# A change to a kernel

A Trainium2 kernel in raw Bass. Each change is traced through the code before it is run; then its result is given, and at the end why.

## The inputs

From the reference program:

~~~python
kernel_name = 'mk_seq_postln_d1_jaxref_r8_d1e1ea'
~~~

The reference program's inputs, by name, type and shape:

~~~text
L0_attn_x: float32 [2, 1024, 256]
L0_attn_wq_w: float32 [256, 256]
L0_attn_wq_b: float32 [256]
L0_attn_wk_w: float32 [64, 256]
L0_attn_wk_b: float32 [64]
L0_attn_wv_w: float32 [64, 256]
L0_attn_wv_b: float32 [64]
L0_attn_cp_w: float32 [256, 256]
L0_attn_cp_b: float32 [256]
L0_ffn_gate_w: float32 [16, 256]
L0_ffn_gate_b: float32 [16]
L0_ffn_w1_shared: float32 [256, 176]
L0_ffn_w2_shared: float32 [176, 256]
L0_ffn_w3_shared: float32 [256, 176]
L0_ffn_w1_routed: float32 [16, 256, 176]
L0_ffn_w2_routed: float32 [16, 176, 256]
L0_ffn_w3_routed: float32 [16, 256, 176]
~~~

## The kernel

This version passes the check below. Parts that the changes do not touch are left out, as marked.

~~~python
from contextlib import ExitStack
import concourse.bass as bass
import numpy as np
from concourse import mybir
F32 = mybir.dt.float32
F32R = mybir.dt.float32r
BF16 = mybir.dt.bfloat16
U16 = mybir.dt.uint16
U32 = mybir.dt.uint32
ALU = mybir.AluOpType
ACT = mybir.ActivationFunctionType
AX_X = mybir.AxisListType.X
P = 128
B, T, C = 2, 1024, 256
NH, G = 16, 4
# ... lines 16 to 18 left out
KC = C // P
TT = T // P
HALF = 512
NHALF = T // HALF
TH = HALF // P
NE, HID, TOPK = 16, 176, 4
# ... lines 25 to 39 left out
assert NHALF * NKV == TT
# ... lines 41 to 43 left out
NT = B * TT
NX = NE + 1
KA, KB, KB2 = P, HID - P, 64
REG = B * T + P
META = 3 * TOPK
ROW = C + META
# ... lines 50 to 63 stand in the diff
    if q:
        return [(i, (h,), c, HALF, c0) for i in range(TH, TT) for h in range(G) for c0, c in ((0, HALF), (HALF, (i + 1) * P - HALF))]
    units = [(0, (0, 1, 2, 3), P, P, 0)] + [(1, (h, h + 1), 2 * P, 2 * P, 0) for h in (0, 2)]
    units += [(i, (h,), (i + 1) * P, HALF, 0) for i in (2, 3) for h in range(G)]
# ... lines 68 to 80 left out
        for lag, name in ((0, "yT"), (1, "cp"), (2, "ln"), (3, "x1T")):
# ... lines 82 to 85 left out
S_KINDS = ("proj", "v", "smax", "norm", "cp", "gate", "rank", "list")
T_KINDS = ("wT", "xT", "st", "mrow", "yT", "x1T")
# ... lines 88 to 106 left out
    if kind in ("st", "pv"):
# ... lines 108 to 117 left out
    after = {("wA", 0, 3): [("evac", 0)]}
# ... lines 119 to 135 left out
        kind = item[0]
# ... lines 137 to 208 left out
        if kind in S_KINDS and len(rings["S"]) >= 4:
            at_ = max(at_, rings["S"][-4])
        if kind in T_KINDS and len(rings["T"]) >= 3:
# ... lines 212 to 217 left out
        kind = item[0]
        if kind in ("split", "evac", "ln"):
# ... lines 220 to 222 left out
        if kind in ("kload", "qload"):
# ... lines 224 to 226 left out
        kind = item[0]
# ... lines 228 to 236 left out
        if kind in T_KINDS:
            rings["T"].append(end + HOP)
        if kind in S_KINDS:
            rings["S"].append(end + HOP)
        end += HOP
        if kind in ("split", "cp") or kind == "st" and item[3] == G - 1 and exp_steps(HEADGROUPS[item[1]][1])[item[2]][2]:
# ... lines 243 to 250 left out
        elif kind in ("kload", "qload"):
# ... lines 252 to 256 left out
        elif kind in ("ln", "gate"):
# ... lines 258 to 263 left out
        at_, item = scatters.pop(0)
# ... lines 265 to 334 left out
        item = streams[rank][at[rank]]
# ... lines 336 to 347 left out
        for item in seq[state[2]:]:
# ... lines 349 to 351 left out
        for to, v in zip((background, parts, lows, scatters), state[5]):
# ... lines 353 to 377 left out
LASTU = [("wU", s) for s in range(10, NX)]
def rows_steps():
# ... lines 380 to 386 stand in the diff
    return steps
# ... lines 388 to 394 stand in the diff
    return {item: n + 1 for n, item in enumerate(i for i in SEQ + LATE if i[0] in kinds)}
S_NO, T_NO = count(*S_KINDS), count(*T_KINDS)
LAST_NORM = [i for i in SEQ if i[0] == "norm"][-1]
BEFORE_LATE = {"S": sum(i[0] in S_KINDS for i in SEQ), "T": sum(i[0] in T_KINDS for i in SEQ)}
PV_NO, EVAC_NO = count("pv"), count("evac")
# ... lines 400 to 407 stand in the diff
QAT = (1, 2, 0)
BOUNDED = "counted on the chip from 16 experts and 80 tiles"
WORDER = [i[1:] for i in SEQ if i[0] == "wsplit"]
AORDER = [u for u in WORDER if u[0] != "wB"]
BORDER = [u for u in WORDER if u[0] == "wB"]
def attention_moe(nc, x, wq_w, wq_b, wk_w, wk_b, wv_w, wv_b, cp_w, cp_b, gate_w, gate_b,
# ... lines 414 to 418 left out
    with ctx:
        def sem(name):
            return ctx.enter_context(nc.semaphore(name))
        def pb(name, shape, dt=F32, stack=ctx):
            return stack.enter_context(nc.psum_tensor(name, shape, dt))
        place = [BASE]
        def sb(name, shape, dt=F32):
            width = 2 if dt is BF16 else 4
            size = -(-int(np.prod(shape[1:])) * width // 32) * 32
            t = nc.alloc_sbuf_tensor_at(name, shape, dt, offset=place[0])
            place[0] += size
            assert place[0] <= TOP, name
            return t
        ident = sb("ident", [P, P])
# ... lines 433 to 440 left out
        gwT = sb("gwT", [P, KC, NE])
# ... lines 442 to 449 left out
        lg = sb("lg", [P, TH, NE])
# ... lines 451 to 471 left out
        st1 = sb("st1", [P, 6])
        mv1 = sb("mv1", [P, 3, 2])
        ve1 = sb("ve1", [P, 3, 1])
        rs1 = sb("rs1", [P, 3, 1])
# ... lines 476 to 479 left out
        st2 = sb("st2", [P, 2, 6])
        mv2 = sb("mv2", [P, NSHP, 2, 2])
        ve2 = sb("ve2", [P, NSHP, 2])
        rs2 = sb("rs2", [P, NSHP, 2])
        sh2 = sb("sh2", [P, NSHP, 2])
        work = place[0]
        xh = sb("xh", [P, 2, 2, KC, P], F32R)
        xl = sb("xl", [P, 2, 2, KC, P], F32R)
        h1 = sb("h1", [P, 2, HID])
        z = sb("z", [P, 2, HID])
        t_ = sb("t", [P, 2, HID])
# ... lines 491 to 500 stand in the diff
        wB = sb("wB", [P, NX, C], F32R)
        wU = sb("wU", [P, NX, 2, KC, 2 * HID], F32R)
        place[0] = at_wA
        wA_raw = sb("wA_raw", [P, NX, 2, C])
        wB_raw = sb("wB_raw", [P, NX, C])
        wU_raw = sb("wU_raw", [P, NX, 2, KC, 2 * HID])
        weights_end = place[0]
        xs = sb("xs", [P, NXS, 2, ROW])
        ys = sb("ys", [P, NYS, 2, C])
        moe_end = place[0]
        place[0] = weights_end - NX * 2 * KC * 2 * HID * 4 + 2 * KC * 2 * HID * 4
        y4 = sb("y4", [P, NT, TOPK, C])
        assert place[0] <= weights_end
        place[0] = weights
# ... lines 515 to 533 left out
        V = [sb("V0", [P, TT, NKV, 2 * HD])]
        wU_at = weights + NX * C * 4
        slot = 2 * KC * 2 * HID * 4
        place[0] = wU_at + 9 * slot - 2 * G * HALF * 2 - KC * 3 * T * 2
        qp = sb("qp", [P, KC, 3, T], BF16)
# ... lines 539 to 555 stand in the diff
        psH = pb("psH", [P, 2, HALF], F32, moe)
        psG = pb("psG", [P, 2, 2, P], F32, moe)
        psR2 = pb("psR2", [P, HALF], F32, moe)
        psY = pb("psY", [P, 2, HALF], F32, moe)
# ... lines 560 to 571 left out
        s_ones = [sem(f"s_ones{b}") for b in range(B)]
        s_x = [[sem(f"s_xload{b}_{h}") for h in range(NHALF)] for b in range(B)]
        s_S = sem("s_S")
        s_Sfree = sem("s_Sfree")
        s_T = sem("s_T")
        s_Tfree = sem("s_Tfree")
# ... lines 578 to 580 left out
        s_kload = [[sem(f"s_kload{b}_{h}") for h in range(NHALF)] for b in range(B)]
# ... lines 582 to 586 left out
        s_pv = sem("s_pv")
        s_evac = sem("s_evac")
        s_var = sem("s_var")
# ... lines 590 to 595 stand in the diff
        s_scat = [sem(f"s_scat{i}") for i in range(GROUPS)]
        s_dve = sem("s_dve")
        s_pool = sem("s_pool")
        s_w = {u: sem("s_wld_" + "_".join(map(str, u))) for u in WORDER + LASTU}
        s_whi = sem("s_whi")
        s_wlo = sem("s_wlo")
        s_whi2 = sem("s_whi2")
        s_wlo2 = sem("s_wlo2")
        s_wlob = sem("s_wlob")
# ... lines 605 to 609 left out
        s_xs = [sem(f"s_xs{i}") for i in range(NXS)]
# ... lines 611 to 617 left out
        s_g = sem("s_g")
# ... lines 619 to 622 left out
        s_y0 = sem("s_y0")
        s_y1 = sem("s_y1")
        s_sel = sem("s_sel")
        s_ysc = [sem(f"s_ysc{i}") for i in range(NYS)]
# ... lines 627 to 632 stand in the diff
        s_rstd2 = sem("s_rstd2")
        s_norm2 = sem("s_norm2")
        s_out = sem("s_out")
        block = ctx.enter_context(nc.Block())
        x1 = x1row[:, :, 0:C]
        ID, WT, DT = slice(C, C + TOPK), slice(C + TOPK, C + 2 * TOPK), slice(C + 2 * TOPK, ROW)
        def tile_of(b, i):
            return b * TT + i
        def shared(m):
            return m < EARLY or m >= EARLY + NRP
        def shared_pair(m):
# ... lines 644 to 651 stand in the diff
                return [a[:, u[1]:u[2], n, :] for a, n in ((wA, 0), (wA, 1), (wA_raw, 1))]
            return [a[:, u[1], n, :, :] for a, n in ((wU, 0), (wU, 1), (wU_raw, 1))]
        def loads_of(u):
            return {"wA": 2 if u[1] == 0 else 1, "wB": 4 if u[1] == 0 else 2, "wU": 2}[u[0]]
        @block.sync
        def _(sp):
            def xload(b, half):
                t0 = b * T + half * HALF
                i0 = b * TT + half * TH
# ... lines 661 to 684 left out
            def load_weights(u):
                s = s_w[u]
                if u[0] == "wU":
                    e = u[1]
                    for n, (rt, shd) in enumerate(((w1_routed, w1_shared), (w3_routed, w3_shared))):
                        src = rt[e - 1] if e else shd
                        sp.dma_start(wU_raw[:, e, 1, :, n * HID:(n + 1) * HID],
                                     src.rearrange("(k p) h -> p k h", p=P)).then_inc(s, 16)
                    return
                lo, hi = u[1:]
                if u[0] == "wA":
                    parts = [(wA_raw[:, :, 1, :], slice(0, KA))]
                else:
                    parts = [(wB_raw[0:KB, :, :], slice(KA, HID)), (wB_raw[KB2:KB2 + KB, :, :], slice(KA, HID))]
                for to, rows in parts:
                    if lo == 0:
                        sp.dma_start(to[:, 0, :], w2_shared[rows, :]).then_inc(s, 16)
                    e0 = max(lo, 1)
                    sp.dma_start(to[:, e0:hi, :],
                                 w2_routed[e0 - 1:hi - 1, rows, :].rearrange("e h d -> h e d")).then_inc(s, 16)
# ... lines 705 to 721 left out
            def run(item):
                kind = item[0]
                if kind == "kload":
                    _, b, half = item
                    for part in range(3):
                        keys_part(b, half, part)
                        if (b, half) == (0, 0):
                            queries_part(0, part)
                elif kind == "qload":
                    s = item[1]
                    if s >= NSLOT:
                        last = 2 * (s - NSLOT) + 1
                        sp.wait_ge(s_T, T_NO[("st", last, len(exp_steps(HEADGROUPS[last][1])) - 1, G - 1)])
                    if s:
                        for part in range(3):
                            queries_part(s, part)
                    if s == 0:
                        xload(1, 0)
                        xload(1, 1)
                    if s == 3:
                        sp.wait_ge(s_const, CONSTS)
                        sp.dma_start(xs_dram[NE * REG:NE * REG + NE * P, :].rearrange("(m p) c -> p m c", p=P),
                                     padrow[:, :].unsqueeze(1).to_broadcast([P, NE, ROW])).then_inc(s_pad, 16)
                elif kind == "mrow":
                    k = item[1]
                    sp.wait_ge(s_Tfree, T_NO[item])
                    g = HEADGROUPS[k][2]
                    sp.dma_start(QS[ROWS:QROWS, QAT[(k // 2) % NSLOT], g % 2 * G:(g % 2 + 1) * G, :]
                                 .rearrange("s h (i t) -> s (h i) t", t=P), MT[:, :]).then_inc(s_mrow, 16)
                elif kind == "wload":
                    freed(item[1:])
                    load_weights(item[1:])
# ... lines 754 to 763 stand in the diff
                    sp.wait_ge(s_bi, 1)
                _, rows = nc.values_load_multi_w_load_instructions(
                    BI[0:1, e0:e0 + 2], engines=(mybir.EngineType.SP,), min_val=0, max_val=NX * REG - P,
# ... lines 767 to 778 stand in the diff
                    sp.wait_ge(s_pad, 16 * NX)
                if n % 2 == 0:
# ... lines 781 to 783 left out
                if n >= NXS:
                    sp.wait_ge(s_xT, EARLY + n - NXS + 1)
# ... lines 786 to 793 stand in the diff
            y4_rows = y4_dram.rearrange("(i p k) c -> p i (k c)", p=P, k=TOPK)
            for n in range(NSHP):
                for i, s in ((2 * n, s_y4a[n]), (2 * n + 1, s_y4b[n])):
                    sp.dma_start(y4[:, i, :, :].rearrange("p k c -> p (k c)"), y4_rows[:, i, :]).then_inc(s, 16)
            for n in range(NSHP):
                sp.wait_ge(s_norm2, 2 * (n + 1))
                sp.dma_start(out[2 * n * P:2 * (n + 1) * P, :].rearrange("(i p) c -> p i c", p=P),
                             x1[:, 2 * n:2 * n + 2, :]).then_inc(s_out, 16)
            sp.wait_ge(s_out, 16 * NSHP)
        @block.gpsimd
        def _(pool):
            chain = [0]
            def link(ins):
                chain[0] += 1
                ins.then_inc(s_pool, 1)
                pool.wait_ge(s_pool, chain[0])
# ... lines 810 to 845 left out
            def run(item):
                kind = item[0]
                if kind == "split":
                    _, b, m, half = item
                    n = PROJ_NO[("proj", b, m, half)] - 1
                    rows = KVW if m == 0 else P
                    part = (kp if m == 0 else qp[:, m - 1, :, :])[:, :, half * HALF:(half + 1) * HALF]
                    pool.wait_ge(s_part2, n + 1)
                    nc.gpsimd.tensor_tensor(part[:, 2, :], rest[0:rows, n % NREST, :], part[:, 1, :], ALU.subtract).then_inc(s_part3, 1)
                elif kind == "norm":
                    b, i = divmod(item[1], NHALF * NKV)
                    if item[1] == 0:
                        pool.wait_ge(s_wload2, 16 * WLOADS2)
                    if i == 0:
                        pool.wait_ge(s_T, T_NO[("xT", b, KC - 1, NHALF - 1)])
                    row = x1[:, tile_of(b, i), :]
                    nc.gpsimd.tensor_tensor(row, row, cpb_b[:, :], ALU.add).then_inc(s_res, 1)
                elif item in SEL_NO:
                    _, k, n, _ = item
                    pool.wait_ge(s_Tfree, T_NO[item])
                    blk = prob[:, (PV_NO[("pv", k, n)] - 1) % NPROB, :, 0:P]
                    nc.gpsimd.affine_select(out=blk, in_=blk, compare_op=ALU.is_ge, fill=0.0, base=0,
                                            pattern=[[0, G], [1, P]], channel_multiplier=-1).then_inc(s_diag, 1)
                elif kind == "cp":
                    n = CP_NO[item] - 1
                    pool.wait_ge(s_var, n + 1)
                    nc.gpsimd.tensor_tensor(rs1[:, n % 3, :], ve1[:, n % 3, :], eps_pow[:, 0:1], ALU.pow).then_inc(s_rs1, 1)
                    pool.wait_ge(s_rs1, n + 1)
                    nc.gpsimd.tensor_scalar(sh1[:, n % 3, :], mv1[:, n % 3, 0:1], rs1[:, n % 3, 0:1], -1.0,
                                            ALU.mult, ALU.mult).then_inc(s_rstd, 1)
                elif kind == "wzero":
                    pool.wait_ge(s_part3, len(PROJ_NO))
                    pool.wait_ge(s_Sfree, max(S_NO[("v", B - 1)], S_NO[("proj", B - 1, KC, 1)]))
                    nc.gpsimd.memset(wB_raw[:, :, :], 0.0).then_inc(s_wzero, 1)
                elif kind == "wsplit":
                    u = item[1:]
                    if u[0] == "wB":
                        return
                    pool.wait_ge(s_whi, WORDER.index(u) + 1)
                    hi, lo, raw = weight_part(u)
                    nc.gpsimd.tensor_tensor(lo, raw, hi.bitcast(F32), ALU.subtract).then_inc(s_wlo, 1)
                elif kind == "scat":
                    scatter_rows(*item[1:])
            for item in SEQ:
# ... lines 890 to 897 stand in the diff
                    pool.wait_ge(s, EARLY + n + 1)
                    nc.gpsimd.indirect_dma_start(
                        y4_dram, bass.IndirectOffsetOnAxis(ap=dst[:, n % NSEL, t:t + 1], axis=0),
                        ys[:, n % NYS, t, :], None, bounds_check=FAR - 1, oob_is_err=False).then_inc(s_ysc[n % NYS], 16)
            for n in range(NSCAT):
                scatter_rows(B - 1, NHALF - 1, n)
            for n in range(NRP):
# ... lines 905 to 913 stand in the diff
                act.dma_start(bq_n[:, m:m + 1], wq_b[m * P:(m + 1) * P].rearrange("(p a) -> p a", a=1)).then_inc(s_wk, 16)
            act.dma_start(wk_n[:, :], wk_w).then_inc(s_wk, 16)
# ... lines 916 to 918 left out
            def run(item):
                kind = item[0]
                if kind in T_KINDS:
                    ps = psR2 if item in LATE else psT[:, (T_NO[item] - 1) % 3, :]
                if kind == "st":
# ... lines 924 to 928 left out
                    act.wait_ge(s_T, T_NO[item])
                    nc.scalar.activation(prob[:, step % NPROB, h, 0:HALF - c0], ps[:, 0:HALF - c0], ACT.Exp).then_inc(s_Tfree, 1)
                elif kind == "evac":
                    k = item[1]
                    if k >= 2:
                        act.wait_ge(s_S, S_NO[("norm", k - 2)])
                    act.wait_ge(s_pv, PV_NO[("pv", k, len(exp_steps(HEADGROUPS[k][1])) - 1)])
                    nc.scalar.copy(O[:, k % 2, :], psO[:, :]).then_inc(s_evac, 1)
                elif kind == "wT":
                    act.wait_ge(s_T, T_NO[item])
                    if item[1] == 0:
                        nc.scalar.copy(wqT[:, :, :], ps.rearrange("p (k o) -> p k o", k=KC)).then_inc(s_Tfree, 1)
                    elif item[1] == 1:
                        o = KC * KVW
                        nc.scalar.copy(wkT[:, :, :], ps[:, 0:o].rearrange("p (k o) -> p k o", k=KC)).then_inc(s_bias, 1)
                        nc.scalar.copy(bq[:, :], ps[:, o:o + KC]).then_inc(s_bias, 1)
# ... lines 945 to 952 left out
                elif kind == "xT":
                    _, b, k, half = item
                    if b and (k, half) == (0, 0):
                        act.wait_ge(s_S, max(S_NO[("v", b - 1)], S_NO[("proj", b - 1, KC, 1)]))
                    act.wait_ge(s_T, T_NO[item])
                    nc.scalar.copy(xT[:, k, half * HALF:(half + 1) * HALF], ps).then_inc(s_Tfree, 1)
                elif kind == "proj":
# ... lines 960 to 969 left out
                    act.wait_ge(s_S, S_NO[item])
                    nc.scalar.activation(part[:, 0, :], psS[0:rows, (S_NO[item] - 1) % 4, 0:HALF], ACT.Identity,
                                         bias=bias).then_inc(s_part1, 1)
                elif kind == "split":
# ... lines 974 to 977 left out
                    act.wait_ge(s_Sfree, S_NO[("proj", b, m, half)])
                    nc.scalar.copy(part[:, 1, :], rest[0:rows, n % NREST, :]).then_inc(s_part2, 1)
                elif kind == "yT":
                    act.wait_ge(s_T, T_NO[item])
                    nc.scalar.copy(yT[:, item[2] % 2, :, :], ps[:, 0:C].rearrange("p (k t) -> p k t", k=KC)).then_inc(s_Tfree, 1)
                elif kind == "ln":
# ... lines 984 to 990 stand in the diff
                    if k:
                        act.wait_ge(s_mrow, 16 * k)
                    act.wait_ge(s_T, T_NO[item])
                    nc.scalar.copy(MT[:, :], ps[0:MROWS * G * TH, :].bitcast(BF16)[:, 0:P]).then_inc(s_Tfree, 1)
# ... lines 995 to 1005 stand in the diff
                    nc.scalar.activation(lg[:, :, :], lg[:, :, :], ACT.Tanh, scale=0.5).then_inc(s_th, 1)
                elif kind == "wsplit":
                    u = item[1:]
                    act.wait_ge(s_w[u], 16 * loads_of(u))
                    if u[0] == "wB":
                        if u[1]:
                            act.wait_ge(s_wlob, BORDER.index(u))
                        nc.scalar.copy(wBt[KB2:P, 0:u[2] - u[1], :], wB_raw[KB2:P, u[1]:u[2], :])
                        nc.scalar.copy(wB[0:KB2, u[1]:u[2], :], wB_raw[0:KB2, u[1]:u[2], :]).then_inc(s_whi, 1)
                    else:
                        hi, lo, raw = weight_part(u)
                        nc.scalar.copy(hi, raw).then_inc(s_whi, 1)
            for item in SEQ:
                run(item)
            def split_rows(m):
# ... lines 1021 to 1023 left out
                nc.scalar.copy(xh[:, m % 2, :, :, :], psX[:, :, :, :]).then_inc(s_xh, 1)
            def first_hidden(m):
# ... lines 1026 to 1029 left out
                nc.scalar.copy(h1[:, :, :], psH[:, :, 0:HID]).then_inc(s_h1, 1)
            def tanh(m):
                if m:
                    act.wait_ge(s_g, m)
                if shared(m):
                    act.wait_ge(s_h1, m + 1)
                    src = h1
                else:
                    act.wait_ge(s_z, m + 1)
                    src = z
# ... lines 1040 to 1045 left out
            def scaled(m):
# ... lines 1047 to 1053 left out
                for t, done in enumerate((s_y0, s_y1)):
                    nc.scalar.activation(ys[:, n % NYS, t, :], psY[:, t, 0:C], ACT.Identity,
                                         scale=sel[:, n % NSEL, t, 0:1]).then_inc(done, 1)
            act.wait_ge(s_pv, len(PV_NO))
            for i in range(-2, NPAIR + 2):
# ... lines 1059 to 1074 left out
                for u in LAST_AT.get(i, ()):
                    act.wait_ge(s_w[u], 32)
                    hi, lo, raw = weight_part(u)
                    nc.scalar.copy(hi, raw).then_inc(s_whi2, 1)
            for n in range(NSHP):
                act.wait_ge(s_shift, n + 1)
                for t in range(2):
                    row = x1[:, 2 * n + t, :]
# ... lines 1083 to 1085 left out
        def _(dve):
            chain = [0]
            def link(ins):
                chain[0] += 1
                ins.then_inc(s_dve, 1)
                dve.wait_ge(s_dve, chain[0])
# ... lines 1092 to 1108 left out
            def run(item):
# ... lines 1110 to 1134 left out
                elif kind == "v":
                    b = item[1]
                    nc.vector.tensor_tensor(V[b][:, :, :, 0:HD], ps[:, 0:HALF].rearrange("p (i v d) -> p i v d", i=TT, v=NKV),
                                            bv_b[:, :].rearrange("p (v d) -> p v d", v=NKV).unsqueeze(1)
                                            .to_broadcast([P, TT, NKV, HD]), ALU.add).then_inc(s_Sfree, 1)
                elif kind == "smax":
# ... lines 1141 to 1145 left out
                    src = ps[:, 0:len(heads) * dist].rearrange("p (h n) -> p h n", h=len(heads))[:, :, 0:cols]
                    nc.vector.tensor_reduce(out=MX[:, c0 // HALF, heads[0]:heads[-1] + 1, i - TH * q], in_=src, op=ALU.max,
                                            axis=AX_X).then_inc(s_Sfree, 1)
                    if n == len(max_units(q)) - 1:
                        dve.wait_ge(s_Sfree, S_NO[item])
# ... lines 1151 to 1154 left out
                        nc.vector.scalar_tensor_tensor(out=M2[:, 1, :], in0=mx, scalar=-1.0, in1=M2[:, 0, :],
                                                       op0=ALU.mult, op1=ALU.subtract).then_inc(s_m2, 1)
                elif kind == "norm":
                    k = item[1]
                    b, q, g = HEADGROUPS[k]
                    if g == 0 and k >= 2 * NKV:
                        dve.wait_ge(s_T, T_NO[("yT", b - 1, q * TH + TH - 1)])
                    if k:
                        dve.wait_ge(s_Sfree, S_NO[("norm", k - 1)])
                    ps = ps[:, 0:HALF].rearrange("p (i h w) -> p i h w", i=TH, h=G)
                    rc4 = rc[:, :].rearrange("p (i h a) -> p i h a", i=TH, a=1)
                    link(nc.vector.reciprocal(rc4, ps[:, :, :, HD:HD + 1]))
                    nc.vector.tensor_tensor(y[q][:, :, g * KVW:(g + 1) * KVW].rearrange("p i (h d) -> p i h d", h=G),
                                            ps[:, :, :, 0:HD], rc4.to_broadcast([P, TH, G, HD]), ALU.mult).then_inc(s_Sfree, 1)
# ... lines 1169 to 1184 stand in the diff
                    t0 = tile_of(b, q * TH)
                    tiles = slice(t0, t0 + TH)
                    dve.wait_ge(s_th, h + 1)
                    link(nc.vector.scalar_tensor_tensor(
                        out=lg[:, :, :], in0=lg[:, :, :], scalar=0.5,
                        in1=gb_b[:, :].unsqueeze(1).to_broadcast([P, TH, NE]), op0=ALU.mult, op1=ALU.add))
                    for i in range(TH):
                        last = nc.vector.max(out=top[:, i, :], in_=lg[:, i, :])
# ... lines 1193 to 1208 left out
                elif kind == "rank":
# ... lines 1210 to 1213 left out
                    nc.vector.tensor_tensor(base[:, :], ps[:, TH * NE:TH * NE + NE], base[:, :], ALU.add).then_inc(s_Sfree, 1)
# ... lines 1215 to 1270 left out
            def low_rows(m):
                dve.wait_ge(s_xh, m + 1)
                nc.vector.tensor_tensor(xl[:, m % 2, :, :, :], psX[:, :, :, :], xh[:, m % 2, :, :, :].bitcast(F32),
                                        ALU.subtract).then_inc(s_xl, 1)
            def product(m):
                dve.wait_ge(s_h1, m + 1)
                if m:
                    dve.wait_ge(s_g, m)
                nc.vector.tensor_tensor(z[:, :, :], h1[:, :, :], psH[:, :, HID:2 * HID], ALU.mult).then_inc(s_z, 1)
            def gated(m):
                dve.wait_ge(s_tanh, m + 1)
                dve.wait_ge(s_z, m + 1)
                if m:
# ... lines 1284 to 1295 stand in the diff
                                        ALU.subtract).then_inc(s_gl, 1)
            def match(n):
                j = n % NSEL
                dve.wait_ge(s_xs[n % NXS], 32 * (n // NXS + 1))
                if n >= NSEL:
                    dve.wait_ge(s_y0, EARLY + n - NSEL + 1)
                    dve.wait_ge(s_y1, EARLY + n - NSEL + 1)
                    dve.wait_ge(s_ysc[n % NYS], 32 * ((n - NSEL) // NYS + 1))
                for t in range(2):
                    row = xs[:, n % NXS, t, :]
# ... lines 1306 to 1311 left out
                nc.vector.tensor_scalar(dst[:, j, :], sel[:, j, :, 1], float(FAR), None, ALU.add).then_inc(s_sel, 1)
            def scaled(m):
# ... lines 1314 to 1320 left out
                for t, s in enumerate((s_y0, s_y1)):
                    row = x1[:, 2 * n + t, :]
                    nc.vector.scalar_tensor_tensor(out=row, in0=psY[:, t, 0:C], scalar=0.5, in1=row,
                                                   op0=ALU.mult, op1=ALU.add).then_inc(s, 1)
            for i in range(-2, NPAIR + 2):
# ... lines 1326 to 1329 left out
                if i + 2 < NPAIR:
                    low_rows(i + 2)
                    if not shared(i + 2):
                        if 2 * (i + 2 - EARLY) in (0, NFULL):
                            dve.wait_ge(s_Sfree, S_NO[("list", int(i + 2 > EARLY))])
                        match(i + 2 - EARLY)
                if 0 <= i + 1 < NPAIR:
                    product(i + 1)
                for item in late(i, 0):
                    run(item)
                if 0 <= i < NPAIR:
                    low_gated(i)
                for item in late(i, 1):
# ... lines 1343 to 1365 stand in the diff
                link(last)
                nc.vector.tensor_scalar(ve2[:, n, :], mv2[:, n, :, 1], EPS, None, ALU.add).then_inc(s_var2, 1)
            def shifts(n):
                dve.wait_ge(s_rstd2, n + 1)
                nc.vector.scalar_tensor_tensor(out=sh2[:, n, :], in0=mv2[:, n, :, 0], scalar=-1.0, in1=rs2[:, n, :],
                                               op0=ALU.mult, op1=ALU.mult).then_inc(s_shift, 1)
            dve.wait_ge(s_y0, NPAIR)
            dve.wait_ge(s_y1, NPAIR)
            for n in range(NSHP):
# ... lines 1375 to 1377 left out
            shifts(NSHP - 1)
        @block.tensor
        def _(pe):
            mm = nc.tensor.matmul
            pe.wait_ge(s_const, 6)
# ... lines 1383 to 1388 stand in the diff
                    ps = psR if kind in S_KINDS else psR2
                    if kind in S_KINDS:
                        pe.wait_ge(s_Sfree, S_NO[item] - 1)
                    else:
                        pe.wait_ge(s_Tfree, T_NO[item] - 1)
                elif kind in S_KINDS:
                    if S_NO[item] > 4:
                        pe.wait_ge(s_Sfree, S_NO[item] - 4)
                    ps = psS[:, (S_NO[item] - 1) % 4, :]
                elif kind in T_KINDS:
                    if T_NO[item] > 3:
                        pe.wait_ge(s_Tfree, T_NO[item] - 3)
                    ps = psT[:, (T_NO[item] - 1) % 3, :]
                if kind == "st":
# ... lines 1403 to 1407 left out
                    mm(ps[:, 0:HALF - c0], KS[b][:, g, j * P:(j + 1) * P],
                       QS[:, QAT[(k // 2) % NSLOT], g % 2 * G + h, c0:HALF], start=True, stop=True).then_inc(s_T, 1)
# ... lines 1410 to 1487 left out
                elif kind == "proj":
# ... lines 1489 to 1495 left out
                    last.then_inc(s_S, 1)
                elif kind == "v":
                    pe.wait_ge(s_Tfree, T_NO[("xT", item[1], KC - 1, NHALF - 1)])
                    if item[1] == 0:
                        pe.wait_ge(s_Tfree, T_NO[("wT", 2)])
# ... lines 1501 to 1504 left out
                    last.then_inc(s_S, 1)
                elif kind == "yT":
                    _, b, i = item
                    k = (b * NHALF + i // TH) * NKV + NKV - 1
                    pe.wait_ge(s_Sfree, S_NO[("norm", k)])
# ... lines 1510 to 1512 left out
                elif kind == "cp":
                    _, b, i = item
                    pe.wait_ge(s_Tfree, max(T_NO[("yT", b, i)], T_NO[("wT", 3)]))
                    for k in range(KC):
                        last = mm(ps[:, 0:C], yT[:, i % 2, k, :], cpT[:, k, :], start=(k == 0), stop=(k == KC - 1))
                    last.then_inc(s_S, 1)
                elif kind == "x1T":
                    _, b, i = item
                    n = LN_NO[("ln", b, i)] - 1
                    pe.wait_ge(s_x1, n + 1)
                    for k in range(KC):
                        last = nc.tensor.transpose(ps[:, k * P:(k + 1) * P], x1[:, tile_of(b, i), k * P:(k + 1) * P], ident[:, :])
                    last.then_inc(s_T, 1)
# ... lines 1526 to 1536 stand in the diff
                    flat = pick[:, :, :].rearrange("p i e -> p (i e)")
                    w = TH * NE
                    mm(ps[:, 0:w], tri_b[:, :], flat, start=True, stop=False)
                    for i in range(1, TH):
                        mm(ps[:, i * NE:w], ones_b[:, :], flat[:, 0:w - i * NE], start=False, stop=(i == TH - 1))
                    for i in range(TH):
                        last = mm(ps[:, w:w + NE], ones_b[:, :], pick[:, i, :], start=(i == 0), stop=(i == TH - 1))
                    last.then_inc(s_S, 1)
                elif kind == "list":
# ... lines 1546 to 1548 left out
                    last.then_inc(s_S, 1)
# ... lines 1550 to 1553 left out
            for item in SEQ:
                if item == LAST_NORM:
                    pe.wait_ge(s_Tfree, BEFORE_LATE["T"])
# ... lines 1557 to 1559 left out
            pe.wait_ge(s_Sfree, BEFORE_LATE["S"])
            pe.wait_ge(s_evac, NK)
            experts = {}
            def rows_back(m):
                if m:
                    pe.wait_ge(s_xl, m)
                if shared(m):
                    pe.wait_ge(s_x1, NT if m >= EARLY else 2 * EARLY)
                    n = shared_pair(m)
                    src = x1row[:, 2 * n:2 * n + 2, :]
                else:
                    n = m - EARLY
                    pe.wait_ge(s_xs[n % NXS], 32 * (n // NXS + 1))
                    src = xs[:, n % NXS, :, :]
# ... lines 1574 to 1614 left out
            def down(m):
                pe.wait_ge(s_gl, m + 1)
                if m:
                    pe.wait_ge(s_y0, m)
                    pe.wait_ge(s_y1, m)
# ... lines 1620 to 1628 left out
            for i in range(-2, NPAIR + 1):
                if i + 2 < NPAIR:
                    rows_back(i + 2)
                if 0 <= i + 1 < NPAIR:
                    up(i + 1)
                for item in late(i, 0):
                    run(item)
                if i in (-2, -1):
                    keep_warm(2)
                if 0 <= i < NPAIR:
                    gated_back(i)
                if i - 1 >= 0:
# ... lines 1641 to 1654 stand in the diff
_INS = ['L0_attn_x', 'L0_attn_wq_w', 'L0_attn_wq_b', 'L0_attn_wk_w', 'L0_attn_wk_b', 'L0_attn_wv_w', 'L0_attn_wv_b',
        'L0_attn_cp_w', 'L0_attn_cp_b', 'L0_ffn_gate_w', 'L0_ffn_gate_b', 'L0_ffn_w1_shared', 'L0_ffn_w2_shared',
        'L0_ffn_w3_shared', 'L0_ffn_w1_routed', 'L0_ffn_w2_routed', 'L0_ffn_w3_routed']
def shape_constants():
    half = HD // 2
    theta = 1.0 / 10000.0 ** (np.arange(half, dtype=np.float32) * 2.0 / HD)
    def rotation(heads, per, scale):
# ... lines 1662 to 1674 left out
def kernel(**inputs):
# ... lines 1676 to 1681 left out
    for name, a in [(n, _np.ascontiguousarray(inputs[n])) for n in _INS] + shape_constants():
# ... lines 1683 to 1685 left out
        args.append(nc.dram_tensor(f"in_{name}_dram", a.shape, _mybir.dt.from_np(a.dtype), kind="ExternalInput").ap())
    args.append(nc.dram_tensor("out_0_dram", (B * T, C), _mybir.dt.float32, kind="ExternalOutput").ap())
# ... lines 1688 to 1690 left out
~~~

## The check

Each version is built for the chip and then run in the instruction-level simulator with its race detector on. The run must end, and the outputs must be finite and agree with the reference within bounds. A version can fail by a data race, a semaphore race, a deadlock, NaN or inf, wrong values, a read of memory that it has not written, or a refusal by the build. The simulator fills memory that was never written with NaN and refuses most reads of bytes that still belong to an earlier tile.

## Change 1, to the kernel above

~~~diff
--- before.py
+++ after.py
@@ -50,14 +50,19 @@
 NTILE = 2 * -(-(B * T * TOPK // P + NE) // 2)
 NRP = NTILE // 2
 NSHP = NT // 2
-EARLY = NSHP - TH // 2
+EARLY = 4
 NFULL = ((GROUPS - 1) * HALF * TOPK - NE * (P - 1)) // P // 4 * 4
 NPAIR = NRP + NSHP
 LASTR = EARLY + NRP - 1
-SUMS = [(n, t) for n in range(NSHP) for t in ((1, 0) if n in (3, 6) else (1,))]
+ADDER = (("pool", "pool"), ("pe", "pe"), ("pool", "dve"), ("pe", "pool"), ("dve", "pe"), ("pool", "pe"), ("dve", "pe"), ("dve", "pe"))
+SUMS = [(n, t) for n in range(NSHP) for t in range(2) if ADDER[n][t] == "pe"]
+FIRST_LATE = [s for s in SUMS if s[0] >= 2][0]
+POOLED = [(n, t) for n in range(NSHP) for t in range(2) if ADDER[n][t] == "pool"]
+POWS_AFTER = {(2, 0): (0,), (3, 1): (1,), (5, 0): (2, 3, 4)}
 FAR = B * T * TOPK
 NXS, NYS, NSEL = 3, 2, 6
 NSCAT = 8
+PAD0 = 5
 HEADGROUPS = [(b, q, g) for b in range(B) for q in range(NHALF) for g in range(NKV)]
 NK = len(HEADGROUPS)
 def max_units(q):
@@ -380,7 +385,7 @@
     b, q = B - 1, NHALF - 1
     steps = []
     for s in range(TH + 3):
-        steps.append([(name, b, q * TH + s - lag) for lag, name in ((0, "yT"), (1, "cp"), (2, "ln"), (3, "x1T"))
+        steps.append([(name, b, q * TH + s - lag) for lag, name in ((0, "yT"), (1, "cp"), (2, "ln"), (3, "x1T"), (4, "logits"))
                       if 0 <= s - lag < TH])
     steps += [[("gate", b, q)], [("route", b, q)], [("hits", b, q)], [("shares", b, q), ("rank", b, q)],
               [("counts", 1)], [("tiles", 1)], [("list", 1)]]
@@ -388,7 +393,8 @@
 SEQ = plan()
 STEPS_LATE = rows_steps()
 LATE = [item for step in STEPS_LATE for item in step]
-SLOTS = dict(zip([(i, second) for i in range(-2, 2) for second in range(2)] + [(i, 0) for i in range(2, 8)], STEPS_LATE))
+SLOTS = dict(zip([(i, second) for i in range(-2, 2) for second in range(2)] + [(2, 0), (3, 0), (3, 1), (4, 0), (5, 0), (6, 0)],
+                 STEPS_LATE))
 def late(i, second):
     return SLOTS.get((i, second), [])
 def count(*kinds):
@@ -400,8 +406,10 @@
 PROJ_NO, CP_NO, LN_NO = count("proj"), count("cp"), count("ln")
 SEL_NO = {item: n + 1 for n, item in enumerate(
     i for i in SEQ if i[0] == "st" and i[3] == G - 1 and exp_steps(HEADGROUPS[i[1]][1])[i[2]][2])}
-LASTCP, LASTGATE = ("cp", B - 1, TT - 1), ("gate", B - 1, NHALF - 1)
-LAST_AT = {-1: LASTU[0:2], 0: LASTU[2:4], 1: LASTU[4:6], 2: LASTU[6:]}
+LASTCP = ("cp", B - 1, TT - 1)
+UNDER = 5
+LAST_AT = {-2: LASTU[0:1], -1: LASTU[1:3], 0: LASTU[3:UNDER], 1: LASTU[UNDER:]}
+LOWS_AFTER = {1: LASTU[0:1], 2: LASTU[1:2], 3: LASTU[2:]}
 BASE, TOP = 16512, 229344
 CONSTS, MASKS = 15, 10
 ONES_PAIR = 1.0019378662109375
@@ -491,10 +499,11 @@
         w_ = sb("w", [P, 2, 2 * P])
         gh = sb("gh", [P, 2, 2, 2, P], F32R)
         gl = sb("gl", [P, 2, 2, 2, P], F32R)
+        x1L = sb("x1L", [P, 2, KC, P])
         work_end = place[0]
         place[0] = work
         prob = sb("prob", [P, NPROB, G, HALF])
-        assert work_end <= place[0]
+        place[0] = max(place[0], work_end)
         at_wA = place[0]
         wA = sb("wA", [P, NX, 2, C], F32R)
         weights = place[0]
@@ -539,17 +548,19 @@
         QS = sb("QS", [QROWS, NSLOT, 2 * G, HALF], BF16)
         KS.append(sb("KS1", [QROWS, NKV, T], BF16))
         V.append(sb("V1", [P, TT, NKV, 2 * HD]))
-        y = [sb(f"y{i}", [P, TH, C]) for i in range(2)]
+        y = [sb("y0", [P, TH, C])]
         O = sb("O", [P, 2, HALF])
+        y.append(sb("y1", [P, TH, C]))
         yT = sb("yT", [P, 2, KC, P])
         cpT = sb("cpT", [P, KC, C])
         assert place[0] <= weights_end, (place[0], weights_end)
         place[0] = weights_end
-        r = sb("r", [P, 3, C])
         x1T = sb("x1T", [P, KC, HALF])
-        rc = sb("rc", [P, G * TH])
         wBt = sb("wBt", [P, 3, C], F32R)
         assert place[0] <= moe_end
+        place[0] = moe_end
+        r = sb("r", [P, 2, C])
+        rc = sb("rc", [P, G * TH])
         moe = ExitStack()
         psR = pb("psR", [P, HALF], F32, moe)
         psX = pb("psX", [P, 2, KC, P], F32, moe)
@@ -590,6 +601,7 @@
         s_rstd = sem("s_rstd")
         s_rs1 = sem("s_rs1")
         s_x1 = sem("s_x1")
+        s_logits = sem("s_logits")
         s_th = sem("s_th")
         s_pick = sem("s_pick")
         s_slot = sem("s_slot")
@@ -627,6 +639,7 @@
         s_y4a = [sem(f"s_y4a_{i}") for i in range(NSHP)]
         s_y4b = [sem(f"s_y4b_{i}") for i in range(NSHP)]
         s_sum = sem("s_sum")
+        s_added = sem("s_added")
         s_shift = sem("s_shift")
         s_st2 = sem("s_st2")
         s_var2 = sem("s_var2")
@@ -644,8 +657,8 @@
             return m if m < EARLY else m - NRP
         def sum_bank(n, t):
             c = slice(0, C) if t else slice(C, 2 * C)
-            return (psX[:, 1 - t, :, :].rearrange("p k t -> p (k t)"), psG[:, 1 - t, :, :].rearrange("p k t -> p (k t)"),
-                    psR[:, c], psR2[:, c], psH[:, 0, c], psH[:, 1, c], psY[:, 0, c], psY[:, 1, c])[n]
+            return (psR[:, c], psR2[:, c], psX[:, 1 - t, :, :].rearrange("p k t -> p (k t)"),
+                    psG[:, 1 - t, :, :].rearrange("p k t -> p (k t)"), psH[:, 0, c], psH[:, 1, c], psY[:, 0, c], psY[:, 1, c])[n]
         def weight_part(u):
             kind = u[0]
             if kind == "wA":
@@ -754,10 +767,8 @@
             for item in SEQ:
                 run(item)
             sp.wait_ge(s_pv, len(PV_NO))
-            for u in LASTU[0:4]:
-                load_weights(u)
-            sp.wait_ge(s_S, S_NO[LASTCP])
-            for u in LASTU[4:]:
+            sp.wait_ge(s_S, S_NO[("norm", NK - 2)])
+            for u in LASTU[:UNDER]:
                 load_weights(u)
             def pads(e0):
                 if e0 == 0:
@@ -767,12 +778,16 @@
                     skip_runtime_bounds_check_because=BOUNDED)
                 for row in rows:
                     sp.dma_start(xs_dram[bass.ds(row, P), :], padrow[:, :]).then_inc(s_pad, 16)
-            sp.wait_ge(s_S, S_NO[LASTGATE])
+            sp.wait_ge(s_S, S_NO[("gate", B - 1, NHALF - 2)])
+            sp.wait_ge(s_wlob, len(BORDER))
             sp.wait_ge(s_Sfree, S_NO[("list", 0)])
             for h in range(GROUPS - 1):
                 sp.wait_ge(s_scat[h], 16 * TH * TOPK)
-            sp.wait_ge(s_wlob, len(BORDER))
             for n in range(NRP):
+                if n == 2:
+                    sp.wait_ge(s_S, S_NO[LASTCP])
+                    for u in LASTU[UNDER:]:
+                        load_weights(u)
                 if 2 * n == NFULL:
                     sp.wait_ge(s_Sfree, S_NO[("list", 1)])
                     sp.wait_ge(s_scat[GROUPS - 1], 16 * TH * TOPK)
@@ -786,8 +801,8 @@
                     sp.wait_ge(s_sel, n - NXS + 1)
                 for t in range(2):
                     sp.dma_start(xs[:, n % NXS, t, :], xs_dram[bass.ds(rows[2 * (n % 2) + t], P), :]).then_inc(s_xs[n % NXS], 16)
-                if 0 <= n - NXS + 1 < NE // 2:
-                    pads(2 * (n - NXS + 1))
+                if 0 <= n - PAD0 < NE // 2:
+                    pads(2 * (n - PAD0))
             sp.wait_ge(s_up, EARLY + NRP)
             for i in range(NYS):
                 sp.wait_ge(s_ysc[i], 32 * ((NRP - i + NYS - 1) // NYS))
@@ -890,8 +905,12 @@
                 run(item)
             pool.wait_ge(s_pv, len(PV_NO))
             nc.gpsimd.memset(w_[:, :, :], 0.0).then_inc(s_gzero, 1)
-            for item in LATE:
-                run(item)
+            for n in range(TH):
+                run(("cp", B - 1, TT - TH + n))
+                for u in LOWS_AFTER.get(n, ()):
+                    pool.wait_ge(s_whi2, LASTU.index(u) + 1)
+                    hi, lo, raw = weight_part(u)
+                    nc.gpsimd.tensor_tensor(lo, raw, hi.bitcast(F32), ALU.subtract).then_inc(s_wlo2, 1)
             def send(n):
                 pool.wait_ge(s_sel, n + 1)
                 for t, s in enumerate((s_y0, s_y1)):
@@ -905,9 +924,23 @@
                 send(n)
                 if NSCAT + n < TH * TOPK:
                     scatter_rows(B - 1, NHALF - 1, NSCAT + n)
-            for n in range(NSHP):
+            def token_rows(n, t):
+                i = 2 * n + t
+                pool.wait_ge((s_y4a, s_y4b)[t][n], 16)
+                link(nc.gpsimd.tensor_tensor(y4[:, i, 0:2, :], y4[:, i, 0:2, :], y4[:, i, 2:4, :], ALU.add))
+                link(nc.gpsimd.tensor_tensor(y4[:, i, 0, :], y4[:, i, 0, :], y4[:, i, 1, :], ALU.add))
+                if n >= EARLY:
+                    pool.wait_ge((s_y0, s_y1)[t], n + NRP + 1)
+                nc.gpsimd.tensor_tensor(x1[:, i, :], x1[:, i, :], y4[:, i, 0, :], ALU.add).then_inc(s_added, 1)
+            def rstd(n):
                 pool.wait_ge(s_var2, n + 1)
                 nc.gpsimd.tensor_tensor(rs2[:, n, :], ve2[:, n, :], eps_pow[:, 0:2], ALU.pow).then_inc(s_rstd2, 1)
+            for n, t in POOLED:
+                token_rows(n, t)
+                for before in POWS_AFTER.get((n, t), ()):
+                    rstd(before)
+            for n in range(5, NSHP):
+                rstd(n)
         @block.scalar
         def _(act):
             for m in range(KC):
@@ -984,7 +1017,7 @@
                     _, b, i = item
                     n = LN_NO[item] - 1
                     act.wait_ge(s_rstd, n + 1)
-                    nc.scalar.activation(x1[:, tile_of(b, i), :], r[:, n % 3, :], ACT.Identity, scale=rs1[:, n % 3, 0:1],
+                    nc.scalar.activation(x1[:, tile_of(b, i), :], r[:, n % 2, :], ACT.Identity, scale=rs1[:, n % 3, 0:1],
                                          bias=sh1[:, n % 3, 0:1]).then_inc(s_x1, 1)
                 elif kind == "mrow":
                     k = item[1]
@@ -995,11 +1028,15 @@
                 elif kind == "x1T":
                     _, b, i = item
                     h = b * NHALF + i // TH
-                    if h and i % TH == 0:
+                    to = x1T[:, :, (i % TH) * P:(i % TH + 1) * P]
+                    if item in LATE:
+                        if i % TH >= 2:
+                            act.wait_ge(s_logits, i % TH - 1)
+                        to = x1L[:, i % 2, :, :]
+                    elif h and i % TH == 0:
                         act.wait_ge(s_S, S_NO[("gate",) + divmod(h - 1, NHALF)])
                     act.wait_ge(s_T, T_NO[item])
-                    nc.scalar.copy(x1T[:, :, (i % TH) * P:(i % TH + 1) * P],
-                                   ps[:, 0:C].rearrange("p (k t) -> p k t", k=KC)).then_inc(s_Tfree, 1)
+                    nc.scalar.copy(to, ps[:, 0:C].rearrange("p (k t) -> p k t", k=KC)).then_inc(s_Tfree, 1)
                 elif kind == "route":
                     _, b, q = item
                     act.wait_ge(s_Sfree, S_NO[("gate", b, q)])
@@ -1169,16 +1206,17 @@
                 elif kind == "cp":
                     _, b, i = item
                     n = CP_NO[item] - 1
-                    if n >= 3:
-                        dve.wait_ge(s_x1, n - 2)
+                    if n >= 2:
+                        dve.wait_ge(s_x1, n - 1)
                     dve.wait_ge(s_res, b * TT + i + 1)
-                    nc.vector.tensor_tensor(r[:, n % 3, :], ps[:, 0:C], x1[:, tile_of(b, i), :], ALU.add).then_inc(s_Sfree, 1)
+                    nc.vector.tensor_tensor(r[:, n % 2, :], ps[:, 0:C], x1[:, tile_of(b, i), :], ALU.add).then_inc(s_Sfree, 1)
                     dve.wait_ge(s_Sfree, S_NO[item])
-                    link(nc.vector.bn_stats(st1[:, :], r[:, n % 3, :]))
+                    link(nc.vector.bn_stats(st1[:, :], r[:, n % 2, :]))
                     link(nc.vector.bn_aggr(mv1[:, n % 3, :], st1[:, :]))
                     nc.vector.tensor_scalar(ve1[:, n % 3, :], mv1[:, n % 3, 1:2], EPS, None, ALU.add).then_inc(s_var, 1)
                 elif kind == "gate":
-                    nc.vector.tensor_copy(lg[:, :, :], ps[:, 0:TH * NE].rearrange("p (i e) -> p i e", i=TH)).then_inc(s_Sfree, 1)
+                    src = psR2[:, C:C + TH * NE] if item in LATE else ps[:, 0:TH * NE]
+                    nc.vector.tensor_copy(lg[:, :, :], src.rearrange("p (i e) -> p i e", i=TH)).then_inc(s_Sfree, 1)
                 elif kind == "route":
                     _, b, q = item
                     h = b * NHALF + q
@@ -1284,12 +1322,10 @@
                     dve.wait_ge(s_gT, m)
                 else:
                     dve.wait_ge(s_gzero, 1)
-                nc.vector.scalar_tensor_tensor(out=w_[:, :, 0:KA], in0=t_[:, :, 0:KA], scalar=1.0, in1=z[:, :, 0:KA],
+                nc.vector.scalar_tensor_tensor(out=w_[:, :, 0:HID], in0=t_[:, :, :], scalar=1.0, in1=z[:, :, :],
                                                op0=ALU.add, op1=ALU.mult)
-                for n in range(2):
-                    last = nc.vector.scalar_tensor_tensor(out=w_[:, :, KA + n * KB2:KA + n * KB2 + KB], in0=t_[:, :, KA:HID],
-                                                          scalar=1.0, in1=z[:, :, KA:HID], op0=ALU.add, op1=ALU.mult)
-                last.then_inc(s_g, 1)
+                nc.vector.scalar_tensor_tensor(out=w_[:, :, KA + KB2:KA + KB2 + KB], in0=t_[:, :, KA:HID], scalar=1.0,
+                                               in1=z[:, :, KA:HID], op0=ALU.add, op1=ALU.mult).then_inc(s_g, 1)
             def low_gated(m):
                 dve.wait_ge(s_gh, m + 1)
                 nc.vector.tensor_tensor(gl[:, m % 2, :, :, :], psG[:, :, :, :], gh[:, m % 2, :, :, :].bitcast(F32),
@@ -1343,23 +1379,21 @@
                     run(item)
                 if i - 1 == LASTR:
                     scaled(LASTR)
-                for u in LAST_AT.get(i - 1, ()):
-                    hi, lo, raw = weight_part(u)
-                    dve.wait_ge(s_whi2, LASTU.index(u) + 1)
-                    nc.vector.tensor_tensor(lo, raw, hi.bitcast(F32), ALU.subtract).then_inc(s_wlo2, 1)
             def token_sums(n):
-                i = 2 * n
-                if (n, 0) in SUMS:
-                    dve.wait_ge(s_sum, SUMS.index((n, 0)) + 1)
-                    nc.vector.bn_stats(st2[:, 0, :], sum_bank(n, 0))
-                else:
-                    dve.wait_ge(s_y4a[n], 16)
-                    link(nc.vector.tensor_tensor(y4[:, i, 0:2, :], y4[:, i, 0:2, :], y4[:, i, 2:4, :], ALU.add))
-                    link(nc.vector.tensor_tensor(y4[:, i, 0, :], y4[:, i, 0, :], y4[:, i, 1, :], ALU.add))
-                    link(nc.vector.tensor_tensor(x1[:, i, :], x1[:, i, :], y4[:, i, 0, :], ALU.add))
-                    nc.vector.bn_stats(st2[:, 0, :], x1[:, i, :])
-                dve.wait_ge(s_sum, SUMS.index((n, 1)) + 1)
-                last = nc.vector.bn_stats(st2[:, 1, :], sum_bank(n, 1))
+                for t in range(2):
+                    i = 2 * n + t
+                    row = x1[:, i, :]
+                    if ADDER[n][t] == "pe":
+                        dve.wait_ge(s_sum, SUMS.index((n, t)) + 1)
+                        row = sum_bank(n, t)
+                    elif ADDER[n][t] == "pool":
+                        dve.wait_ge(s_added, POOLED.index((n, t)) + 1)
+                    else:
+                        dve.wait_ge((s_y4a, s_y4b)[t][n], 16)
+                        link(nc.vector.tensor_tensor(y4[:, i, 0:2, :], y4[:, i, 0:2, :], y4[:, i, 2:4, :], ALU.add))
+                        link(nc.vector.tensor_tensor(y4[:, i, 0, :], y4[:, i, 0, :], y4[:, i, 1, :], ALU.add))
+                        link(nc.vector.tensor_tensor(row, row, y4[:, i, 0, :], ALU.add))
+                    last = nc.vector.bn_stats(st2[:, t, :], row)
                 link(last)
                 for t in range(2):
                     last = nc.vector.bn_aggr(mv2[:, n, t, :], st2[:, t, :])
@@ -1383,6 +1417,11 @@
             for n in range(WARM):
                 mm(psS[:, 0, :], ones_b[:, :], ones_b[:, :].unsqueeze(1).to_broadcast([P, HALF // P, P]), start=True, stop=True)
             pe.wait_ge(s_const, MASKS)
+            def late_logits(i):
+                for k in range(KC):
+                    last = mm(psR2[:, C + i * NE:C + (i + 1) * NE], x1L[:, i % 2, k, :], gwT[:, k, :],
+                              start=(k == 0), stop=(k == KC - 1))
+                return last
             def run(item):
                 kind = item[0]
                 if item in LATE and kind in S_KINDS + T_KINDS:
@@ -1526,11 +1565,19 @@
                 elif kind == "gate":
                     _, b, q = item
                     pe.wait_ge(s_Tfree, T_NO[("x1T", b, q * TH + TH - 1)])
+                    if item in LATE:
+                        late_logits(TH - 1).then_inc(s_S, 1)
+                        return
                     for i in range(TH):
                         for k in range(KC):
                             last = mm(ps[:, i * NE:(i + 1) * NE], x1T[:, k, i * P:(i + 1) * P], gwT[:, k, :],
                                       start=(k == 0), stop=(k == KC - 1))
                     last.then_inc(s_S, 1)
+                elif kind == "logits":
+                    i = item[2] % TH
+                    if i < TH - 1:
+                        pe.wait_ge(s_Tfree, T_NO[("x1T",) + item[1:]])
+                        late_logits(i).then_inc(s_logits, 1)
                 elif kind == "rank":
                     _, b, q = item
                     pe.wait_ge(s_pick, b * NHALF + q + 1)
@@ -1641,14 +1688,12 @@
                     down(i - 1)
                 for item in late(i, 1):
                     run(item)
-            pe.wait_ge(s_y0, NPAIR)
-            pe.wait_ge(s_y1, NPAIR)
-            for n in range(2):
-                mm(sum_bank(n, 1), ident[:, :], x1[:, 2 * n + 1, :], start=True, stop=False)
             for n, t in SUMS:
+                if (n, t) == FIRST_LATE:
+                    pe.wait_ge(s_y0, NPAIR)
+                    pe.wait_ge(s_y1, NPAIR)
                 pe.wait_ge((s_y4a, s_y4b)[t][n], 16)
-                if t == 0 or n > 1:
-                    mm(sum_bank(n, t), ident[:, :], x1[:, 2 * n + t, :], start=True, stop=False)
+                mm(sum_bank(n, t), ident[:, :], x1[:, 2 * n + t, :], start=True, stop=False)
                 for k in range(TOPK):
                     last = mm(sum_bank(n, t), ident[:, :], y4[:, 2 * n + t, k, :], start=False, stop=(k == TOPK - 1))
                 last.then_inc(s_sum, 1)
~~~

### Trace

1. The hunks, in order.
 - Constants: EARLY goes from 6 to 4. ADDER, SUMS, FIRST_LATE, POOLED, POWS_AFTER and PAD0 are new or changed.
 - `rows_steps` adds a "logits" item at lag 4. SLOTS is rewritten. LAST_AT, UNDER and LOWS_AFTER are new or changed.
 - SBUF: x1L is new, y0/O/y1 are reordered, r shrinks to two slots, and r and rc move behind moe_end.
 - Semaphores s_logits and s_added are new. `sum_bank` is permuted.
 - SP: LASTU loads and pads move.
 - Pool: low splits, `token_rows` and `rstd`.
 - ACT: `ln` uses r n%2, and the late x1T goes to x1L.
 - DVE: the cp ring, the late gate read from psR2, `gated`, and `token_sums`.
 - PE: `late_logits`, and the sums at the tail.

2. SLOTS length. `range(TH + 3)` is 7 steps plus 7 more, so 14. SLOTS gives 8 + 6 = 14 keys. Logits(0..2) fall in steps 4, 5, 6, and logits(3) is done by the gate. Closed.

3. Could the early LASTU loads overwrite live attention data? From qp, QS starts at 9 slots − 8192 (a slot is 2·2·352·4 = 5632). With `QAT` of length 3, QS is 24576, KS1 8192 and V1 4096, reaching +28672. Then y0 runs to 32768, O to 36864, y1 to 40960, and yT and cpT to 45056 = 8·5632, flush with weights_end. LASTU[:5] are slots 10–14, ending at +33792. They touch y0 and O[0] (32768–34816), but not O[1]. SP waits `S_NO[("norm", NK - 2)]`, after O[0]'s last transposes, and s_pv covers V1, KS and QS. Slots 15 and 16 wait for LASTCP, after the readers of y1, yT and cpT. Closed.

4. Do r, rc or x1T collide with xs? r and rc now lie past moe_end. x1T is protected by the wait on gate(B−1, NHALF−2), since late transposes go to x1L. wBt is protected by s_wlob. x1L overlaps prob at most, and ACT waits for every pv first. `sb` asserts against TOP, but the total cannot be formed from the printed lines.

5. r ring of two: cp n waits `s_x1 >= n-1`, which is ln n−2, the last reader of slot n%2. n=2 waits 1 and n=15 waits 14. Closed. x1L ring: x1T i=2 waits s_logits 1 and i=3 waits 2, so slot i%2 has been read. Closed.

6. Can Pool and ACT block each other over LASTU? ACT splits index 0 at i=−2, 1–2 at −1, 3–4 at 0 and 5–6 at 1. Pool waits s_whi2 1 after cp 1, 2 after cp 2, and 3..7 after cp 3. All four cp items precede the last waits. SP loads 15 and 16 at n=2 after LASTCP, which PE issues at i=0. No cycle appears.

7. pads: n=5..12 issue pads(0..14), before n=NFULL/2=16 if GROUPS is 4. `gated`: columns 0:176 and 192:240 are written, the same cells as before. Closed.

8. Pool sums: POOLED is (0,0),(0,1),(2,0),(3,1),(5,0). For n<4 the x1 rows were finished before the y4 load, because Pool's own `send` waited s_y0/s_y1 up to EARLY+NRP. (5,0) waits `n + NRP + 1`. Powers: rstd(0) follows (2,0), rstd(1) follows (3,1), and 2–4 follow (5,0). Each needs only s_added values already posted, plus PE sums. DVE's shifts find them without a cycle. Pool's operands are all SBUF. Closed.

9. PE sums: SUMS is (1,0),(1,1),(3,0),(4,1),(5,1),(6,1),(7,1), and FIRST_LATE is (3,0). psG, psH and psY are used only after s_y0 and s_y1 reach NPAIR. The n=1 pair uses psR2, columns C:2C and then 0:C, the same bank. Does anything hold DVE's read of (1,0) away from PE's write of (1,1)? DVE waits `SUMS.index((n, t)) + 1` = 1 for t=0, while (1,1) raises s_sum to 2 later. PE writes (1,1) after waiting only y4b[1], and no wait on DVE stands between them. The removed code listed (3,1) before (3,0), and DVE took t=0 first, so both groups were complete before either read. Here the order is reversed. The columns are disjoint, but the bank and quadrants are shared.

10. Late logits. They go to psR2[:, C + i·16 ...], and late T items put their transposes at psR2[:, 0:C]. psR2 is [P, 512] fp32, one bank. Does the wait before `late_logits` cover every reader of the bank? In step 4 (i=0, first part) PE runs cp(3), x1T(1), logits(0). x1T(1) waits `T_NO[item] - 1`, transposes, and increments s_T. ACT, on `act.wait_ge(s_T, T_NO[item])`, then copies psR2[:, 0:C] to x1L[1]. PE goes on to logits(0), whose wait is `T_NO[("x1T",) + item[1:]]`, that is x1T(0), already met by the previous wait. It then writes psR2[:, 256:272] in two matmuls.

11. Nothing orders that write against ACT's copy of x1T(1): ACT's release raises s_Tfree to T_NO[x1T(1)], one above what logits(0) asked. Step 5 repeats this with x1T(2) and logits(1), and step 6 with x1T(3) and logits(2). Only the gate, for logits(3), waits for the last copy. The Trainium skill, in PSUM — Partial Sum Buffer, states that a TensorE write and a ScalarE read of one bank and quadrant collide even at disjoint columns, and that hardware raises an error instead of stalling. The old path kept psR2 strictly serial through s_Tfree − 1, and the late gate in psR through s_Sfree − 1.

12. Are the values otherwise sound? Each logits group is k=0 start, k=1 accumulate, with nothing in between. Later transposes clear bits but leave data at C:C+64, so DVE's gate copy from psR2[:, C:C+64] after s_S reads four complete tiles. Apart from the bank, the arithmetic holds. The ACT source rows for the final norm are left out.

13. Weighing. The layout, rings and semaphore counts close, and no deadlock or stale byte was found. Two unordered same-bank pairs remain: ACT's x1T copy against the following logits write in psR2, met first and three times over, and DVE's read of sum (1,0) against PE's (1,1). Bytes do not overlap in either, so the outcome depends on the detector judging by bank. Were it to pass, the riskiest access would be the early load into slot 14 over O[0], closed by the norm NK−2 wait. The forecast is a PSUM bank conflict at the late logits.

Verdict before the run: it fails with a data race (chance of passing: 42 in 100).

### Result

The version failed with a data race.

~~~text
PsumBankConflict: PSUM bank conflict (core 0): Activation READ(psR2) and the earlier PE WRITE(psR2) both use PSUM bank 5, partitions 0-31, and nothing orders them: the earlier instruction is PE instruction #1794 and engine Activation is only synchronized with PE instructions through #1792.
Prior Instruction I-9532 :  PE Matmult out=[dt.float32@psR2_set+256:[[512, 128], [1, 16]]] in=[dt.float32@gwT_58_set+16:[[32, 128], [1, 16]], dt.float32@x1L_110_set+128:[[512, 128], [1, 128]]] start_tensor_calc=False stop_tensor_calc=True tile_size=(128, 128) tile_position=(0, 0)  update:S[s_logits]++1
Current Instruction I-3359 : ACT TensorCopy wait:S[s_T]>=442 out=[dt.float32@x1L_110_set+256:[[512, 128], [1, 256]]] in=[dt.float32@psR2_set:[[512, 128], [1, 256]]]  update:S[s_Tfree]++1
~~~

## Trying a fix

Step 11 of the trace names this pair. PE #1794 is logits(0), writing `psR2` from column 256; ACT's `s_T` >= 442 copy into `x1L` slot 1 is x1T(1). A repair must place logits before the next transposes. Step 9's pair, sums (1,0) and (1,1) in `psR2`, needs a wait too.

~~~diff
--- before.py
+++ after.py
@@ -386,5 +386,5 @@
     steps = []
     for s in range(TH + 3):
-        steps.append([(name, b, q * TH + s - lag) for lag, name in ((0, "yT"), (1, "cp"), (2, "ln"), (3, "x1T"), (4, "logits"))
+        steps.append([(name, b, q * TH + s - lag) for lag, name in ((0, "yT"), (1, "cp"), (2, "ln"), (4, "logits"), (3, "x1T"))
                       if 0 <= s - lag < TH])
     steps += [[("gate", b, q)], [("route", b, q)], [("hits", b, q)], [("shares", b, q), ("rank", b, q)],
@@ -1385,5 +1385,5 @@
                     row = x1[:, i, :]
                     if ADDER[n][t] == "pe":
-                        dve.wait_ge(s_sum, SUMS.index((n, t)) + 1)
+                        dve.wait_ge(s_sum, max(SUMS.index(s) for s in SUMS if s[0] == n) + 1)
                         row = sum_bank(n, t)
                     elif ADDER[n][t] == "pool":
~~~

Each logits(i) already waits for ACT's copy of x1T(i), then precedes the transposes of x1T(i+1), whose `s_T` increment orders the next copy after both writes. The ring still closes: x1T(2) needs logits(0) and x1T(3) needs logits(1). DVE's wait for (1,0) becomes 2, and PE reaches that without DVE's reads. Step and semaphore counts stay unchanged. The remaining risk is a fault in the left-out tail lines or the SBUF total, hidden until now. Chance of passing: 70 in 100.

The patched version passed the check.

The run confirms no unordered pair in `psR2`; it was not run on a chip. The patch cures the fault, giving up the copy of x1T(i+1) beside logits(i) and DVE's read of (1,0) beside PE's write of (1,1), a wait no run tested alone. "A repair must place logits before the next transposes" is too strong: waiting for that copy also serves. "Each logits(i)" excludes logits(3), which the gate covers.

## Why change 1 failed

The deciding rule, in the message and in the Trainium skill's PSUM page, is that two engines may not be unordered in one bank and quadrant. The page measured the error even at disjoint columns, and wrong data in most colliding reads, so a chip is exposed whenever the accesses overlap in time (this kernel: not run there). Before the change the gate wrote the logits, in `psR`, after the last x1T copy.

The trace in hindsight. The forecast was right. Steps 10 and 11 decided it, naming logits(0) against the copy of x1T(1).

The result settles the doubt of step 13: between two engines in PSUM the detector judges by bank and quadrant, not by bytes. The second pair, of step 9, is real by the code though not run to a message. The patched version removes it by waiting for the largest index of that n plus one, which is 2.

Steps 3, 4, 7 and 8 leaned on left-out lines: `NSLOT` for the layout (the printed `assert NHALF * NKV == TT` fixes `NKV` at 4, and the shapes in DVE's `v` item then fix `HD` at 16), the order of `SEQ` for the last readers of `y0`, which step 3 does not treat, the space total, `GROUPS`, and the place of DVE's `shifts`. Step 8 is wrong that each power needs only `s_added` values and PE sums: those of n = 2 and n = 4 also need sums that DVE adds itself, where `ADDER` says "dve". Those sums themselves wait only for y4 loads, and the waits ahead of them on DVE (`s_added`, `s_rstd2`) need only Pool results that come earlier in Pool's order than the power in question, so no cycle follows. None affects the finding.

To carry over. When matmuls are added beside other results in a shared PSUM bank, check that each new write is ordered against every read and write by another engine in the same bank and quadrants, whatever the columns, not just against the copy that supplies its own operand.
